# A change to a kernel

A Trainium2 kernel in raw Bass. Each change is traced through the code before it is run; then its result is given, and at the end why.

## The inputs

From the reference program:

~~~python
kernel_name = 'mk_conv_attn_hybrid_d2_conv_nchw256_r2_5ba38e'
~~~

The reference program's inputs, by name, type and shape:

~~~text
x: float32 [2, 128, 32, 32]
L0_conv_wq: float32 [128, 128]
L0_conv_bq: float32 [128]
L0_conv_wk: float32 [128, 128]
L0_conv_bk: float32 [128]
L0_conv_wv: float32 [128, 128]
L0_conv_bv: float32 [128]
L0_conv_gamma: float32 [128]
L0_conv_beta: float32 [128]
L1_attn_Wqkv: float32 [128, 3072]
L1_attn_bqkv: float32 [3072]
L1_attn_W0: float32 [1024, 128]
L1_attn_b0: float32 [128]
L1_ffn_Wr: float32 [128, 8]
L1_ffn_br: float32 [8]
L1_ffn_W1: float32 [8, 128, 256]
L1_ffn_b1: float32 [8, 256]
L1_ffn_W2: float32 [8, 256, 128]
L1_ffn_b2: float32 [8, 128]
L1_ffn_gamma: float32 [128]
L1_ffn_beta: float32 [128]
~~~

## The kernel

This version passes the check below. Parts that the changes do not touch are left out, as marked.

~~~python
from contextlib import ExitStack
import concourse.bass as bass
from concourse import mybir
F32 = mybir.dt.float32
BF16 = mybir.dt.bfloat16
F32R = mybir.dt.float32r
U32 = mybir.dt.uint32
ALU = mybir.AluOpType
ACT = mybir.ActivationFunctionType
AX_X = mybir.AxisListType.X
P = 128
NEG = -1.0e30
BIG = 3.0e38
BAND_KEYS = 362
def build(nc, t):
    x_in, out = t["x"], t["out"]
    B, C, H, W = x_in.shape
    HW = H * W
    N = B * HW
    assert C == P and W == 32 and B == 2
# ... lines 21 to 28 stand in the diff
    BUFS = 4
    D = C
    HEADS = t["L1_attn_Wqkv"].shape[1] // (3 * D)
    GROUP_AT = [0]
# ... lines 33 to 37 left out
    E = t["L1_ffn_Wr"].shape[1]
    FF = t["L1_ffn_W1"].shape[2]
    FC = FF // P
    TOPK = 2
    CAPACITY = float(-(-N * 1.25 // E))
    def segments(section, image):
        first_row = (2 * section + image) * HW
        pieces = []
        for r in range(3):
            lo, hi = GROUP_AT[r], GROUP_AT[r + 1]
# ... lines 48 to 55 left out
    with ctx:
        def sb(name, shape, dt=F32):
            return ctx.enter_context(nc.sbuf_tensor(name, shape, dt))
        def sem(name):
            return ctx.enter_context(nc.semaphore(name))
        ps = ctx.enter_context(nc.psum_tensor("ps", [P, 8 * 512], F32))
        def bank(n, lo=0, hi=512, rows=P):
            return ps[0:rows, n * 512 + lo:n * 512 + hi]
        def slot(n, lo=0, hi=1024):
            return ps[:, n * 1024 + lo:n * 1024 + hi]
        ident = sb("ident", [P, P])
        ident_b = sb("ident_b", [P, P], BF16)
# ... lines 68 to 73 stand in the diff
        conv_ws = sb("conv_ws", [P, 2, 3, C])
# ... lines 75 to 89 stand in the diff
        w2 = sb("w2", [P, E, FC, D])
        wr = sb("wr", [P, E])
        score_scale = sb("score_scale", [P, 1])
        br = sb("br", [1, E])
        xq = sb("xq", [P, N])
# ... lines 95 to 104 stand in the diff
        conv_o = conv_e[:, :, :].rearrange("p b n -> p (b n)")[:, 0:N]
        x1 = sb("x1", [P, N])
        ROWS = N // P
# ... lines 108 to 110 left out
        norm_eps = sb("norm_eps", [P, 1])
        st = sb("st", [P, 64])
        bn6 = sb("bn6", [P, 6, 6])
        table_probe = sb("table_probe", [P, 8])
        with ExitStack() as early:
            probs = early.enter_context(nc.sbuf_tensor("probs", [P, BUFS, KEYS], F32))
            probsT = early.enter_context(nc.sbuf_tensor("probsT", [P, BUFS, KEYS], F32))
            conv_q_hi = early.enter_context(nc.sbuf_tensor("conv_q_hi", [P, N], F32R))
            conv_q_lo = early.enter_context(nc.sbuf_tensor("conv_q_lo", [P, N], F32R))
        with ExitStack() as middle:
            kT_hi, kT_lo, qT_hi, qT_lo = (
                middle.enter_context(nc.sbuf_tensor(n, [P, 2, HW], F32R)) for n in ("kT_hi", "kT_lo", "qT_hi", "qT_lo"))
# ... lines 123 to 128 left out
        hid_lo = sb("hid_lo", [P, 2, FC, 512], F32R)
        w1_hi = sb("w1_hi", [P, 2, TOPK, FF], F32R)
        w1_lo = sb("w1_lo", [P, 2, TOPK, FF], F32R)
        negmax = sb("negmax", [P, BUFS])
        psums = sb("psums", [P, BUFS])
# ... lines 134 to 140 stand in the diff
        xn_hi = sb("xn_hi", [P, N], F32R)
        xn_lo = sb("xn_lo", [P, N], F32R)
        exps = sb("exps", [P, 2, HW], BF16)
# ... lines 144 to 173 left out
        top_i = sb("top_i", [P, 2, E], U32)
        b1s = sb("b1s", [P, 2, TOPK, FC])
        b2s = sb("b2s", [P, 2, TOPK])
        hid = conv_o[:, :].rearrange("p (n f c) -> p n f c", n=2, f=FC)
        tokens_out = xv[:, :, :].rearrange("p b n -> p (b n)")
# ... lines 179 to 199 stand in the diff
        vb_ps, vb_sb, vbT_ps, vbT_sb = (sem(n) for n in ("vb_ps", "vb_sb", "vbT_ps", "vbT_sb"))
        def ln_sems(k):
            return {n: sem(f"ln{k}_{n}") for n in (
                "mean", "centred", "square", "var", "sqrt", "rstd", "spread", "out")}
        LN = [ln_sems(k) for k in range(3)]
        hi_ready, k_split, q_full, q_split = (sem(n) for n in ("hi_ready", "k_split", "q_full", "q_split"))
        staged, job_ps, exp_done, tile_maxed, diag_saved = (sem(n) for n in (
            "w_head_staged", "job_ps", "exp_done", "tile_maxed", "diag_saved"))
        bq_ready = sem("bq_ready")
        a_exp, a_sum, a3_ready, aT_ps, aT_sb = (sem(n) for n in ("a_exp", "a_sum", "a3_ready", "aT_ps", "aT_sb"))
        xv_ready = sem("xv_ready")
        v_staged = [sem(f"v_staged{p}") for p in range(2)]
        ab_ps = [sem(f"ab_ps{b}") for b in range(2)]
        xs_sb = [sem(f"xs_sb{b}") for b in range(2)]
        xs_used = [sem(f"xs_used{b}") for b in range(2)]
        t1_ready, t1_beta = sem("t1_ready"), sem("t1_beta")
        mb_ready, lg_ps, r_in, r_exp = (sem(n) for n in ("mb_ready", "logits_ps", "r_in", "r_exp"))
        idx_ready, w1_ready, w2_ready = sem("idx_ready"), sem("w1_ready"), sem("w2_ready")
        h_ps, h_full, h_sb, h_lo, y_ps, u_ready = (sem(n) for n in (
            "h_ps", "h_full", "h_sb", "h_lo", "y_ps", "u_ready"))
        xn_hi_ready, xn_lo_ready = sem("xn_hi_ready"), sem("xn_lo_ready")
        out_ready = sem("out_ready")
        LN_PARTS = [((0, 1, 2, 3),), ((0, 1, 2, 3),), ((0, 1, 2), (3,))]
# ... lines 223 to 245 stand in the diff
                           ap=[list(start.ap[0]), [RUN, P // RUN], [RUN + 1, RUN]])
        THIRDS = ((0, 22, 0), (22, 43, 2), (43, 64, 1))
        def in_loop(eng, first, end, body, *tail):
            for i in range(first):
# ... lines 250 to 274 left out
        SLOTS = 4
        block = ctx.enter_context(nc.Block())
        @block.sync
# ... lines 278 to 297 stand in the diff
            sp.dma_start(wr[:, :], t["L1_ffn_Wr"]).then_inc(ffn_in, 16)
            sp.dma_start(br[:, :], t["L1_ffn_br"].rearrange("(a e) -> a e", a=1)).then_inc(ffn_in, 16)
            of = out.rearrange("b c h w -> c b (h w)")
            for n in range(4):
                sp.wait_ge(out_ready, n + 1)
                b, half = n // 2, n % 2
                sp.dma_start(of[:, b, half * 512:(half + 1) * 512],
                             conv_o[:, n * 512:(n + 1) * 512]).then_inc(out_sem, 16)
            sp.wait_ge(out_sem, 64)
        @block.gpsimd
        def _(pool):
            g = nc.gpsimd
            count = [0]
            def step(inst):
# ... lines 312 to 317 stand in the diff
            pool.wait_ge(ident_made, 1)
            g.tensor_copy(ident_b[:, :], ident[:, :]).then_inc(consts, 1)
            g.memset(ones[:, :], 1.0).then_inc(consts, 1)
            g.memset(mean_w[:, :], 1.0 / C).then_inc(consts, 1)
            gv = group_w[:, :].rearrange("p (g k) -> p g k", k=GN_SIZE)
# ... lines 323 to 332 stand in the diff
            g.affine_select(out=row_sel[:, :, :], in_=row_sel[:, :, :], compare_op=ALU.not_equal, fill=1.0,
                            base=0, pattern=[[-1, ROWS], [0, P]], channel_multiplier=1).then_inc(norm_consts, 1)
            step(g.memset(head_sel[:, :, :], 0.0))
            for part in range(3):
                inst = g.affine_select(out=head_sel[:, :, :], in_=head_sel[:, :, :], compare_op=ALU.not_equal,
                                       fill=1.0, base=-part * HEADS, pattern=[[-1, HEADS], [0, P]],
                                       channel_multiplier=1)
                if part < 2:
                    step(inst)
                else:
                    inst.then_inc(consts, 1)
# ... lines 344 to 355 stand in the diff
                src = wqkv[:, :, :, at_head(h)].rearrange("p j d o -> p j (d o)")
                g.tensor_copy(w_head[:, 0, :, :], src).then_inc(staged, 1)
                g.tensor_tensor(w_head[:, 1, :, :], src, score_scale[:, 0:1].broadcast_to([P, 3 * D])
                                .rearrange("p (j d) -> p j d", j=3), ALU.mult).then_inc(staged, 1)
            stage(0)
            pool.wait_ge(vb_sb, 1)
            for part, (src, rest) in enumerate(((vb, vb_rest), (vb_rest, vb), (vb, None))):
                for copy in range(3):
                    g.tensor_copy(vb3[:, :, part, copy, :], src[:, :, :]).then_inc(vb3_ready, 1)
# ... lines 365 to 367 left out
            def queries_remainder(b, count):
                pool.wait_ge(q_full, count * 3 + 3)
# ... lines 370 to 383 left out
                            pool.wait_ge(job_ps, PRE + h * PER_HEAD + tensor_jobs(False).index(("queries", 1, 0)) + 1)
# ... lines 385 to 401 left out
            for c in range(4):
                pool.wait_ge(xn_hi_ready, c + 1)
                at = slice(c * 512, (c + 1) * 512)
# ... lines 405 to 408 left out
            for b in range(2):
                for k in range(TOPK):
# ... lines 411 to 415 left out
                    g.tensor_tensor(w1_lo[:, b, k, :], chosen, w1_hi[:, b, k, :].bitcast(F32), ALU.subtract)\
                        .then_inc(w1_ready, 1)
        @block.scalar
# ... lines 419 to 447 stand in the diff
                a.activation(conv_q_hi[:, c * 512:(c + 1) * 512], bank(JOB_BANK["q", c]), ACT.Identity,
                             bias=conv_b[:, 0, c // 2:c // 2 + 1]).then_inc(q_sb, 1)
            def take_job(kind, c):
                if kind == "k":
# ... lines 452 to 454 left out
            act.wait_ge(cb_sb, 3)
            for kind, c in FIRST_JOBS:
                take_job(kind, c)
            for s in range(CONV_STEPS):
                n = conv_at(s, LAG_T)
                if n is not None:
                    act.wait_ge(ct_ps, n + 1)
                    a.copy(probsT[:, n % BUFS, :], bank(out_bank(n), 0, KEYS)).then_inc(ct_sb, 1)
                n = conv_at(s, 0)
                if n is not None:
                    act.wait_ge(cm_sb, n + 1)
                    a.activation(probs[:, n % BUFS, 0:BAND], probs[:, n % BUFS, 0:BAND], ACT.Exp,
                                 bias=negmax[:, n % BUFS:n % BUFS + 1], scale=-1.0,
                                 accum_out=psums[:, n % BUFS:n % BUFS + 1]).then_inc(ce_sb, 1)
                n = conv_at(s, LAG_V)
                if n is not None:
                    b, i = n // PER_IMAGE, n % PER_IMAGE
                    act.wait_ge(co_ps, n + 1)
                    if n == 0:
                        act.wait_ge(zeroed, 2)
# ... lines 475 to 480 stand in the diff
                for n in range(first, end):
                    act.wait_ge(f_T_ps, n + 1)
                    a.copy(wvT(n), bank(n)).then_inc(f_T_sb, 1)
            def take_folded(first, end):
                for n in range(first, end):
                    act.wait_ge(f_m_ps, n + 1)
                    a.copy(fold_flat[:, n * 512:(n + 1) * 512], bank(FOLD_AT[n])).then_inc(f_m_sb, 1)
            take_transposed(0, 2)
            act.wait_ge(bn_eps, 1)
            a.activation(st[:, 26:27], st[:, 26:27], ACT.Sqrt).then_inc(bn_root, 1)
# ... lines 491 to 493 left out
            for b in range(2):
                for lo, hi, _ in THIRDS:
                    a.activation(conv_e[:, b, lo * RUN:hi * RUN], conv_e[:, b, lo * RUN:hi * RUN], ACT.Relu,
                                 scale=st[:, 30:31], bias=st[:, 31:32]).then_inc(bn_relu, 1)
            take_transposed(4, FOLD_BANKS)
            def squares_of(k):
                for c in range(4):
                    act.wait_ge(LN[k]["centred"], c + 1)
                    a.activation(squares[:, c * 512:(c + 1) * 512], centred[:, c * 512:(c + 1) * 512],
                                 ACT.Square).then_inc(LN[k]["square"], 1)
# ... lines 504 to 514 left out
            def evacuate(kind, b, h, s, count):
                section = 1 if "keys" in kind else 0
                dst, bias = (kT_hi, bqkv) if section else (qT_hi, bqkv_q)
# ... lines 518 to 522 left out
                if section == 0:
                    for lo, hi, j, _ in groups(section, b):
                        a.activation(queries_full[:, lo:hi], slot(s, lo, hi), ACT.Identity,
                                     bias=bias[:, j, at_head(h)]).then_inc(q_full, 1)
# ... lines 527 to 571 left out
            def gelu(n):
                b, k = n // 4, n % 2
                act.wait_ge(w2_ready, 4 * (b * TOPK + k) + 1)
                for f in range(FC):
# ... lines 576 to 578 left out
                    a.activation(hid[:, n % 2, f, :], bank(2 * (n % 2) + f), ACT.Gelu,
                                 bias=b1s[:, b, k, f:f + 1]).then_inc(h_full, 1)
                for f in range(FC):
# ... lines 582 to 584 left out
                    a.copy(hid_hi[:, n % 2, f, :], hid[:, n % 2, f, :]).then_inc(h_sb, 1)
            def square(c):
                act.wait_ge(LN[2]["centred"], c + 1)
                a.activation(squares[:, c * 512:(c + 1) * 512], centred[:, c * 512:(c + 1) * 512],
                             ACT.Square).then_inc(LN[2]["square"], 1)
# ... lines 590 to 597 left out
            root(2, 1, 6)
        @block.tensor
# ... lines 600 to 644 stand in the diff
                project_job(*STEP_JOB[s])
            pe.wait_ge(mask_in, 16)
            pe.wait_ge(zeroed, 1)
            for s in range(CONV_STEPS):
# ... lines 649 to 670 stand in the diff
                    for k in range(3):
                        last = nc.tensor.transpose(bank(out_bank(n), k * P, (k + 1) * P),
                                                   probs[:, n % BUFS, k * P:(k + 1) * P], ident[:, :])
                    last.then_inc(ct_ps, 1)
# ... lines 675 to 688 stand in the diff
                                           ident[:, :])
                if n % 4 == 3:
                    last.then_inc(f_T_ps, 1)
            pe.wait_ge(w0_in, 16)
# ... lines 693 to 820 left out
            def values(h2):
                for p in range(2):
                    h = h2 * 2 + p
                    pe.wait_ge(v_staged[p], h2 * 2 + 2)
                    broadcast(h, p, 0)
                    if not (isinstance(h, int) and h == 0):
                        value_products(h - 1, 1 - p, 1)
                    broadcast(h, p, 1)
                    value_products(h, p, 0)
# ... lines 830 to 847 left out
            def hidden(n):
                b, half, k = n // 4, n // 2 % 2, n % 2
# ... lines 850 to 853 left out
                at = slice((n // 2) * 512, (n // 2 + 1) * 512)
                for f in range(FC):
                    of = slice(f * P, (f + 1) * P)
                    tgt = bank(2 * (n % 2) + f)
# ... lines 858 to 860 left out
            def outputs(n):
                b, half, k = n // 4, n // 2 % 2, n % 2
# ... lines 863 to 868 left out
                for f in range(FC):
                    tgt = bank(4 + c % 2)
# ... lines 871 to 899 left out
        def _(dve):
            v = nc.vector
            count = [0]
            def step(inst):
# ... lines 904 to 949 stand in the diff
                at = slice(c * 512, (c + 1) * 512)
# ... lines 951 to 960 stand in the diff
                dve.wait_ge(cx_sb, tiles)
                v.bn_stats(bn6[:, stats[0], :], conv_e[:, b, lo:hi]).then_inc(dve_step, 1)
                stats[0] += 1
                count[0] += 1
            def fold_sheared(b):
                dve.wait_ge(cx_sb, (b + 1) * PER_IMAGE)
# ... lines 967 to 973 stand in the diff
                if n is not None:
                    w = n % BUFS
                    if n >= BUFS:
                        dve.wait_ge(ct_ps, n - BUFS + 1)
                    dve.wait_ge(cs_ps, n + 1)
                    tgt = bank(score_bank(n), 0, BAND)
                    v.tensor_scalar(probs[:, w, 0:BAND], tgt, 0.0, -NEG, ALU.is_equal, ALU.mult).then_inc(cg_sb, 1)
# ... lines 981 to 985 left out
                if n is not None:
                    w = n % BUFS
                    dve.wait_ge(ce_sb, n + 1)
                    v.reciprocal(precip[:, w:w + 1], psums[:, w:w + 1]).then_inc(cr_sb, 1)
# ... lines 990 to 999 stand in the diff
                    channel_stats(0, 512, HW, PER_IMAGE)
            channel_stats(1, 256, 768, 14)
            channel_stats(1, 768, 896, 15)
            channel_stats(1, 896, HW, 16)
            fold_sheared(1)
            channel_stats(1, 0, 256, 16)
            dve.wait_ge(dve_step, count[0])
            step(v.bn_aggr(st[:, 24:26], bn6[:, :, :]))
            v.tensor_scalar(st[:, 26:27], st[:, 25:26], 1e-5, None, ALU.add).then_inc(bn_eps, 1)
            dve.wait_ge(bn_root, 1)
            step(v.reciprocal(st[:, 26:27], st[:, 26:27]))
            step(v.tensor_tensor(st[:, 30:31], st[:, 26:27], VEC["L0_conv_gamma"], ALU.mult))
            step(v.tensor_tensor(st[:, 27:28], st[:, 24:25], st[:, 30:31], ALU.mult))
            v.tensor_tensor(st[:, 31:32], VEC["L0_conv_beta"], st[:, 27:28], ALU.subtract).then_inc(bn_aff, 1)
# ... lines 1014 to 1031 left out
            def normalise(k, c, spread_bank, out_to, sums=None):
                dve.wait_ge(LN[k]["spread"], c + 1)
                at = slice(c * 512, (c + 1) * 512)
                if sums is None:
                    inst = v.tensor_tensor(out_to[:, at], centred[:, at], bank(spread_bank), ALU.mult)
                else:
                    inst = v.tensor_tensor_reduce(out=out_to[:, at], in0=bank(spread_bank), in1=centred[:, at],
# ... lines 1039 to 1048 left out
            def keys_remainder(b, h, s, count):
                dve.wait_ge(hi_ready, 6 if isinstance(count, int) and count == 0 else count * 6 + 3)
                for lo, hi, j, _ in groups(1, b):
                    inst = v.scalar_tensor_tensor(kT_lo[:, b, lo:hi], slot(s, lo, hi), bqkv[:, j, at_head(h)],
# ... lines 1053 to 1110 left out
                    v.scalar_tensor_tensor(t1[:, b * HW + r:(b + 1) * HW:3], slot(b, lo, hi), VEC["L1_attn_b0"],
                                           x1[:, b * HW + r:(b + 1) * HW:3], ALU.add, ALU.add)\
# ... lines 1113 to 1219 left out
def kernel(**inputs):
# ... lines 1221 to 1226 left out
    for name in _INS:
        a = np.ascontiguousarray(inputs[name])
        arrays[f"in_{name}"] = a
        tensors[name] = nc.dram_tensor(f"in_{name}", a.shape, mybir.dt.from_np(a.dtype), kind="ExternalInput").ap()
    tensors["out"] = nc.dram_tensor("out_0", inputs["x"].shape, F32, kind="ExternalOutput").ap()
    _, _, h, w = inputs["x"].shape
    hw = h * w
    place = np.arange(hw)
# ... lines 1235 to 1241 stand in the diff
    inside = (row >= 0) & (row < h) & (col >= 0) & (col < w)
# ... lines 1243 to 1251 stand in the diff
        "band": np.where(np.stack(pieces, axis=1), 0.0, -NEG).astype(ml_dtypes.bfloat16),
    }
    for name, a in layouts.items():
        arrays[f"laid_{name}"] = np.ascontiguousarray(a)
# ... lines 1256 to 1259 left out
~~~

## The check

Each version is built for the chip and then run in the instruction-level simulator with its race detector on. The run must end, and the outputs must be finite and agree with the reference within bounds. A version can fail by a data race, a semaphore race, a deadlock, NaN or inf, wrong values, a read of memory that it has not written, or a refusal by the build. The simulator fills memory that was never written with NaN and refuses most reads of bytes that still belong to an earlier tile.

## Change 1, to the kernel above

~~~diff
--- before.py
+++ after.py
@@ -21,8 +21,7 @@
     GN_SIZE = C // 32
     BAND = BAND_KEYS
     KEYS = 3 * P
-    BLOCKS = (HW - P + KEYS) // P
-    RING = BLOCKS * P
+    BLOCKS = HW // P
     RUN = 16
     LINES = HW // RUN
     SHEARED = HW + RUN * RUN
@@ -68,6 +67,7 @@
         ones = sb("ones", [P, P])
         mean_w = sb("mean_w", [P, P])
         group_w = sb("group_w", [P, P])
+        apart_w = sb("apart_w", [P, P])
         head_sel = sb("head_sel", [9 * HEADS, HEADS, P], BF16)
         x = sb("x", [P, N])
         conv_wT = sb("conv_wT", [P, 3, C])
@@ -75,15 +75,15 @@
         conv_b = sb("conv_b", [P, 3, 2])
         NVEC = 8
         NROWS = NVEC + E * FC + E
-        rows = sb("rows", [NROWS, P])
-        cols = sb("cols", [P, NROWS])
+        NCOLS = NROWS + 3 * HEADS
+        cols = sb("cols", [P, NCOLS])
         VEC = {n: cols[:, i:i + 1] for i, n in enumerate(
             ["L0_conv_bq", "L0_conv_bk", "L0_conv_bv", "L0_conv_gamma", "L0_conv_beta",
              "L1_attn_b0", "L1_ffn_gamma", "L1_ffn_beta"])}
         b1_all = cols[:, NVEC:NVEC + E * FC].rearrange("p (e f) -> p e f", f=FC)
         b2_all = cols[:, NVEC + E * FC:NROWS]
+        bqkv = cols[:, NROWS:NCOLS].rearrange("p (j h) -> p j h", j=3)
         wqkv = sb("wqkv", [P, 3, D, HEADS])
-        bqkv = sb("bqkv", [P, 3, HEADS])
         bqkv_q = sb("bqkv_q", [P, 3, HEADS])
         w0 = sb("w0", [P, HEADS, D])
         w1 = sb("w1", [P, E, FF])
@@ -95,10 +95,9 @@
         centred = xq
         with ExitStack() as conv_only:
             conv_k_hi, conv_k_lo = (
-                conv_only.enter_context(nc.sbuf_tensor(n, [P, 2, RING], F32R)) for n in ("conv_k_hi", "conv_k_lo"))
+                conv_only.enter_context(nc.sbuf_tensor(n, [P, 2, HW], F32R)) for n in ("conv_k_hi", "conv_k_lo"))
         squares = sb("squares", [P, N])
         xn = sb("xn", [P, N])
-        sb("rest_of_conv_k", [P, 4 * (RING - HW)])
         queries_full = xq[:, 0:HW]
         vtok = sb("vtok", [P, 2, BLOCKS, C])
         conv_e = sb("conv_e", [P, 2, SHEARED])
@@ -134,7 +133,7 @@
         precip = sb("precip", [P, BUFS])
         w_head = sb("w_head", [P, 2, 3, D])
         with ExitStack() as key_input:
-            xk = key_input.enter_context(nc.sbuf_tensor("xk", [P, 2, RING], F32))
+            xk = key_input.enter_context(nc.sbuf_tensor("xk", [P, 2, HW], F32))
         fold = sb("fold", [P, HEADS, 3, D])
         with ExitStack() as conv_mask:
             band = conv_mask.enter_context(nc.sbuf_tensor("band_sb", [P, PER_IMAGE, BAND], BF16))
@@ -179,21 +178,21 @@
         xq_in, xk_in = ([sem(f"{n}_landed{b}") for b in range(2)] for n in ("xq", "xk"))
         x_in_sem = sem("x_landed")
         mask_in = sem("mask_landed")
-        conv_w_in, rows_in, wqkv_in, w0_in, ffn_in = (sem(n) for n in (
-            "conv_w_landed", "rows_landed", "wqkv_landed", "w0_landed", "ffn_landed"))
+        conv_w_in, cols_in, wqkv_in, w0_in, ffn_in = (sem(n) for n in (
+            "conv_w_landed", "cols_landed", "wqkv_landed", "w0_landed", "ffn_landed"))
         out_sem = sem("out_stored")
         consts, ident_made = sem("consts"), sem("ident_made")
         pool_step, dve_step = sem("pool_step"), sem("dve_step")
-        gn_stats, gn_mean, gn_q, gn_var, gn_aff = (sem(n) for n in (
-            "gn_stats", "gn_mean", "gn_q", "gn_var", "gn_aff"))
+        gn_stats, gn_apart, gn_square, gn_var, gn_root, gn_rstd = (sem(n) for n in (
+            "gn_stats", "gn_apart", "gn_square", "gn_var", "gn_root", "gn_rstd"))
         ws_ready = [sem(f"ws_ready{b}") for b in range(2)]
-        cols_ps, cols_sb, cb_ps, cb_sb = (sem(n) for n in ("cols_ps", "cols_sb", "cb_ps", "cb_sb"))
+        cb_ps, cb_sb = (sem(n) for n in ("cb_ps", "cb_sb"))
         k_ps, k_sb, k_lo_sb, q_ps, q_sb, q_lo_sb, v_ps, v_sb = (sem(n) for n in (
             "k_ps", "k_sb", "k_lo_sb", "q_ps", "q_sb", "q_lo_sb", "v_ps", "v_sb"))
         zeroed, folded = sem("zeroed"), sem("folded")
         cs_ps, cg_sb, cm_sb, ce_sb, cr_sb, cn_sb, ct_ps, ct_sb, co_ps, cx_sb = (
             sem(n) for n in ("cs_ps", "cg_sb", "cm_sb", "ce_sb", "cr_sb", "cn_sb", "ct_ps", "ct_sb", "co_ps", "cx_sb"))
-        gn_eps, gn_root, bn_eps, bn_root = (sem(n) for n in ("gn_eps", "gn_root", "bn_eps", "bn_root"))
+        bn_eps, bn_root = (sem(n) for n in ("bn_eps", "bn_root"))
         bn_aff, bn_relu, x1_ready = sem("bn_aff"), sem("bn_relu"), sem("x1_ready")
         f_T_ps, f_T_sb, f_m_ps, f_m_sb = (sem(n) for n in ("fold_T_ps", "fold_T_sb", "fold_m_ps", "fold_m_sb"))
         vb3_ready, norm_consts = sem("vb3_ready"), sem("norm_consts")
@@ -223,23 +222,23 @@
         CONV_TILES = N // P
         LAG_T, LAG_V = 2, 3
         CONV_STEPS = CONV_TILES + LAG_V
-        K_CHUNKS, V_CHUNKS = -(-RING // 512), -(-BLOCKS // 4)
+        CHUNKS = HW // 512
         def score_bank(n):
             return n % 3
         def out_bank(n):
             return 3 + n % 3
         def conv_at(step, lag):
             return step - lag if 0 <= step - lag < CONV_TILES else None
-        def k_chunk(c):
-            lo = c % K_CHUNKS * 512
-            return c // K_CHUNKS, lo, min(lo + 512, RING)
-        def v_chunk(c):
-            lo = c % V_CHUNKS * 4
-            return c // V_CHUNKS, lo, min(lo + 4, BLOCKS)
-        FIRST_JOBS = (("k", 0), ("q", 0), ("k", 1), ("v", 0))
-        STEP_JOB = dict(enumerate((("q", 1), ("v", 1), ("k", 2), ("v", 2), ("k", 3), ("q", 2), ("k", 4), ("v", 3),
-                                   ("q", 3), ("v", 4), ("k", 5), ("v", 5))))
-        JOB_BANK = dict(zip(FIRST_JOBS, (6, 7, 5, 4))) | {job: 6 + s % 2 for s, job in STEP_JOB.items()}
+        def of_chunk(c):
+            return c // CHUNKS, c % CHUNKS * 512
+        def shift_at(b, j):
+            return bank((j - 1) % 3, 0, 1) if b == 0 else bank(4, j, j + 1)
+        FIRST_JOBS = (("k", 0), ("q", 0), ("k", 1))
+        STEP_JOB = {0: ("v", 0), 1: ("q", 1), 2: ("v", 1), 4: ("k", 2), 5: ("q", 2), 6: ("k", 3), 7: ("v", 2),
+                    9: ("q", 3), 10: ("v", 3)}
+        STEP_OF = {job: s for s, job in STEP_JOB.items()}
+        JOB_BANK = dict(zip(FIRST_JOBS, (6, 7, 5))) | {job: 6 + n % 2 for n, job in enumerate(STEP_JOB.values())}
+        PREVIOUS_IN_BANK = dict(zip(STEP_JOB.values(), FIRST_JOBS[:2] + tuple(STEP_JOB.values())))
         def sheared(b, i):
             start = conv_e[:, b, i * P:i * P + P]
             return bass.AP(tensor=start.tensor, offset=start.offset,
@@ -278,20 +277,12 @@
         def _(sp):
             for b in range(2):
                 sp.dma_start(xq[:, b * HW:(b + 1) * HW], t["x_queries"][:, b, :]).then_inc(xq_in[b], 16)
-            sp.dma_start(xk[:, 0, :], t["x_keys"][:, 0, :]).then_inc(xk_in[0], 16)
-            sp.dma_start(band[:, :, :], t["band"]).then_inc(mask_in, 16)
-            sp.dma_start(xk[:, 1, :], t["x_keys"][:, 1, :]).then_inc(xk_in[1], 16)
-            for i in range(0, NVEC, 2):
-                n = list(VEC)[i]
-                sp.dma_start(rows[i:i + 1, :], t[n].rearrange("(a c) -> a c", a=1)).then_inc(rows_in, 16)
-            sp.dma_start(bqkv[:, :, :],
-                         t["L1_attn_bqkv"].rearrange("(j d h) -> d j h", j=3, h=HEADS)).then_inc(wqkv_in, 16)
-            sp.wait_ge(conv_w_in, 16)
-            sp.wait_ge(rows_in, 16 * (NVEC + 2))
+                sp.dma_start(xk[:, b, :], t["x_keys"][:, b, :]).then_inc(xk_in[b], 16)
+            sp.wait_ge(xq_in[1], 16)
+            sp.dma_start(wqkv[:, :, :, :],
+                         t["L1_attn_Wqkv"].rearrange("c (j d h) -> c j d h", j=3, h=HEADS)).then_inc(wqkv_in, 16)
             sp.dma_start(x[:, :].rearrange("p (b n) -> p b n", b=2), x_in.rearrange("b c h w -> c b (h w)"))\
                 .then_inc(x_in_sem, 16)
-            sp.dma_start(wqkv[:, :, :, :],
-                         t["L1_attn_Wqkv"].rearrange("c (j d h) -> c j d h", j=3, h=HEADS)).then_inc(wqkv_in, 16)
             sp.dma_start(w1[:, :, :], t["L1_ffn_W1"].rearrange("e c f -> c e f")).then_inc(ffn_in, 16)
             sp.dma_start(w2[:, :, :, :],
                          t["L1_ffn_W2"].rearrange("e (g f) c -> f e g c", f=P)).then_inc(ffn_in, 16)
@@ -312,6 +303,7 @@
                 inst.then_inc(pool_step, 1)
                 count[0] += 1
                 pool.wait_ge(pool_step, count[0])
+            g.memset(norm_eps[:, :], 1e-5).then_inc(norm_consts, 1)
             step(g.memset(ident[:, :], 0.0))
             g.affine_select(out=ident[:, :], in_=ident[:, :], compare_op=ALU.not_equal, fill=1.0, base=0,
                             pattern=[[-1, P]], channel_multiplier=1).then_inc(ident_made, 1)
@@ -323,10 +315,9 @@
             step(g.memset(group_w[:, :], 1.0 / GN_SIZE))
             step(g.affine_select(out=gv, in_=gv, compare_op=ALU.is_ge, fill=0.0, base=0,
                                  pattern=[[-GN_SIZE, C // GN_SIZE], [0, GN_SIZE]], channel_multiplier=1))
-            g.affine_select(out=gv, in_=gv, compare_op=ALU.is_ge, fill=0.0, base=GN_SIZE - 1,
-                            pattern=[[GN_SIZE, C // GN_SIZE], [0, GN_SIZE]], channel_multiplier=-1)\
-                .then_inc(consts, 1)
-            g.memset(norm_eps[:, :], 1e-5).then_inc(norm_consts, 1)
+            step(g.affine_select(out=gv, in_=gv, compare_op=ALU.is_ge, fill=0.0, base=GN_SIZE - 1,
+                                 pattern=[[GN_SIZE, C // GN_SIZE], [0, GN_SIZE]], channel_multiplier=-1))
+            g.tensor_tensor(apart_w[:, :], ident[:, :], group_w[:, :], ALU.subtract).then_inc(consts, 1)
             step(g.memset(mean_window[:, :], 0.0))
             g.memset(mean_window[:, ROWS - 1:ROWS], 1.0 / C).then_inc(norm_consts, 1)
             step(g.memset(row_sel[:, :, :], 0.0))
@@ -344,12 +335,13 @@
             g.memset(probs[:, :, BAND:KEYS], 0.0).then_inc(zeroed, 1)
             g.memset(conv_e[:, :, :], 0.0).then_inc(zeroed, 1)
             pool.wait_ge(conv_w_in, 16)
-            pool.wait_ge(gn_aff, 1)
+            pool.wait_ge(gn_rstd, 4)
             g.tensor_scalar(conv_ws[:, 1, 1:3, :], conv_wT[:, 1:3, :], st[:, 23:24], 1.0, ALU.mult, ALU.mult)\
                 .then_inc(ws_ready[1], 1)
             g.tensor_scalar(conv_ws[:, 1, 0, :], conv_wT[:, 0, :], st[:, 23:24], -1.0, ALU.mult, ALU.mult)\
                 .then_inc(ws_ready[1], 1)
-            pool.wait_ge(wqkv_in, 32)
+            pool.wait_ge(cols_in, 16)
+            pool.wait_ge(wqkv_in, 16)
             step(g.memset(score_scale[:, :], SCORE_SCALE))
             g.tensor_scalar(bqkv_q[:, :, :], bqkv[:, :, :], SCORE_SCALE, None, ALU.mult).then_inc(bq_ready, 1)
             def stage(h):
@@ -419,29 +411,31 @@
         def _(act):
             a = nc.scalar
             act.dma_start(conv_wT[:, :, :], t["conv_wT"]).then_inc(conv_w_in, 16)
-            act.dma_start(rows[NVEC:NVEC + E * FC, :],
-                          t["L1_ffn_b1"].rearrange("e (g f) -> (e g) f", f=P)).then_inc(rows_in, 16)
-            act.dma_start(rows[NVEC + E * FC:NROWS, :], t["L1_ffn_b2"]).then_inc(rows_in, 16)
-            for i in range(1, NVEC, 2):
-                n = list(VEC)[i]
-                act.dma_start(rows[i:i + 1, :], t[n].rearrange("(a c) -> a c", a=1)).then_inc(rows_in, 16)
+            act.dma_start(cols[:, :], t["columns"]).then_inc(cols_in, 16)
+            act.dma_start(band[:, :, :], t["band"]).then_inc(mask_in, 16)
+            act.wait_ge(mask_in, 16)
             act.dma_start(w0[:, :, :], t["L1_attn_W0"].rearrange("(d h) c -> d h c", h=HEADS)).then_inc(w0_in, 16)
             probes = [0]
             def load_table(function):
                 n = probes[0]
                 probes[0] += 1
                 a.activation(table_probe[:, n:n + 1], ones[:, 0:1], function)
-            act.wait_ge(consts, 4)
+            act.wait_ge(consts, 2)
             load_table(ACT.Sqrt)
-            act.wait_ge(cols_ps, 1)
-            a.copy(cols[:, :], bank(1, 0, NROWS)).then_inc(cols_sb, 1)
-            act.wait_ge(gn_eps, 1)
-            a.activation(st[:, 22:24], st[:, 22:24], ACT.Sqrt).then_inc(gn_root, 1)
+            def group_root(b):
+                act.wait_ge(gn_apart, b + 1)
+                a.activation(st[:, 16 + b:17 + b], bank(3 + b, 0, 1), ACT.Square).then_inc(gn_square, 1)
+                act.wait_ge(gn_var, b + 1)
+                a.activation(st[:, 20 + b:21 + b], bank(3 + b, 2, 3), ACT.Sqrt, bias=norm_eps[:, :])\
+                    .then_inc(gn_root, 1)
+            act.wait_ge(norm_consts, 1)
+            group_root(0)
+            group_root(1)
             load_table(ACT.Exp)
             def take_keys(c):
-                b, lo, hi = k_chunk(c)
+                b, lo = of_chunk(c)
                 act.wait_ge(k_ps, c + 1)
-                a.activation(conv_k_hi[:, b, lo:hi], bank(JOB_BANK["k", c], 0, hi - lo), ACT.Identity,
+                a.activation(conv_k_hi[:, b, lo:lo + 512], bank(JOB_BANK["k", c]), ACT.Identity,
                              bias=conv_b[:, 1, b:b + 1]).then_inc(k_sb, 1)
             def take_queries(c):
                 act.wait_ge(q_ps, c + 1)
@@ -475,6 +469,8 @@
                     a.activation(sheared(b, i), bank(out_bank(n), KEYS, 512).rearrange("p (j r) -> p j r", r=RUN),
                                  ACT.Identity, bias=conv_b[:, 2, b:b + 1]).then_inc(cx_sb, 1)
                 if s in STEP_JOB:
+                    if STEP_JOB[s] == ("k", CHUNKS):
+                        act.wait_ge(cb_sb, 6)
                     take_job(*STEP_JOB[s])
             load_table(ACT.Sqrt)
             def take_transposed(first, end):
@@ -600,45 +596,57 @@
         def _(pe):
             mm = nc.tensor.matmul
             pe.wait_ge(ident_made, 1)
-            pe.wait_ge(rows_in, 16 * (NVEC + 2))
-            nc.tensor.transpose(bank(1, 0, NROWS), rows[:, :], ident[0:NROWS, 0:NROWS]).then_inc(cols_ps, 1)
             pe.wait_ge(consts, 4)
-            pe.wait_ge(gn_stats, 1)
-            mm(bank(2, 0, 2), group_w[:, :], st[:, 0:2], start=True, stop=True).then_inc(gn_mean, 1)
-            pe.wait_ge(gn_q, 1)
-            mm(bank(3, 0, 2), group_w[:, :], st[:, 8:10], start=True, stop=True).then_inc(gn_var, 1)
+            def group_apart(b):
+                pe.wait_ge(gn_stats, b + 1)
+                mm(bank(3 + b, 0, 1), apart_w[:, :], st[:, 4 + 2 * b:5 + 2 * b], start=True, stop=True)
+                mm(bank(3 + b, 1, 2), group_w[:, :], st[:, 4 + 2 * b:5 + 2 * b], start=True, stop=True)
+                mm(bank(3 + b, 2, 3), group_w[:, :], st[:, 5 + 2 * b:6 + 2 * b], start=True, stop=False)\
+                    .then_inc(gn_apart, 1)
+            def group_variance(b):
+                pe.wait_ge(gn_square, b + 1)
+                mm(bank(3 + b, 2, 3), group_w[:, :], st[:, 16 + b:17 + b], start=False, stop=True)\
+                    .then_inc(gn_var, 1)
+            def mean_shift(b, j):
+                mm(shift_at(b, j), conv_ws[:, b, j, :], st[:, 18 + b:19 + b],
+                   start=True, stop=True).then_inc(cb_ps, 1)
+            group_apart(0)
+            group_variance(0)
             pe.wait_ge(conv_w_in, 16)
-            pe.wait_ge(gn_aff, 1)
-            for j in range(3):
-                last = mm(bank(0, 2 * j, 2 * j + 2), conv_wT[:, j, :], st[:, 19:21], start=True, stop=True)
-            last.then_inc(cb_ps, 1)
             def project_job(kind, c):
                 to = JOB_BANK[kind, c]
                 if kind == "v":
-                    b, lo, hi = v_chunk(c)
-                    for k in range(lo, hi):
-                        last = mm(bank(to, (k - lo) * P, (k - lo + 1) * P), xk[:, b, k * P:(k + 1) * P],
+                    b, lo = of_chunk(c)
+                    for k in range(4):
+                        last = mm(bank(to, k * P, (k + 1) * P), xk[:, b, lo + k * P:lo + (k + 1) * P],
                                   conv_ws[:, b, 2, :], start=True, stop=True)
                     last.then_inc(v_ps, 1)
                 elif kind == "k":
-                    b, lo, hi = k_chunk(c)
-                    mm(bank(to, 0, hi - lo), conv_ws[:, b, 1, :], xk[:, b, lo:hi], start=True, stop=True)\
+                    b, lo = of_chunk(c)
+                    mm(bank(to), conv_ws[:, b, 1, :], xk[:, b, lo:lo + 512], start=True, stop=True)\
                         .then_inc(k_ps, 1)
                 else:
                     mm(bank(to), conv_ws[:, c // 2, 0, :], xq[:, c * 512:(c + 1) * 512], start=True, stop=True)\
                         .then_inc(q_ps, 1)
             def taken(kind, c):
                 pe.wait_ge({"k": k_lo_sb, "q": q_lo_sb, "v": v_sb}[kind], c + 1)
+            pe.wait_ge(ws_ready[0], 1)
+            mean_shift(0, 1)
+            pe.wait_ge(xk_in[0], 16)
+            project_job("k", 0)
             pe.wait_ge(ws_ready[0], 2)
-            pe.wait_ge(xk_in[0], 16)
-            pe.wait_ge(xq_in[0], 16)
-            for kind, c in FIRST_JOBS:
-                project_job(kind, c)
+            mean_shift(0, 0)
+            project_job("q", 0)
+            project_job("k", 1)
+            pe.wait_ge(ws_ready[0], 3)
+            mean_shift(0, 2)
+            group_apart(1)
+            group_variance(1)
             def step_job(s):
                 if s not in STEP_JOB:
                     return
-                taken(*(FIRST_JOBS[s] if s < 2 else STEP_JOB[s - 2]))
-                if STEP_JOB[s] == ("k", K_CHUNKS):
+                taken(*PREVIOUS_IN_BANK[STEP_JOB[s]])
+                if STEP_JOB[s] == ("k", CHUNKS):
                     pe.wait_ge(ws_ready[1], 2)
                     pe.wait_ge(xk_in[1], 16)
                     pe.wait_ge(xq_in[1], 16)
@@ -649,22 +657,28 @@
                 n = conv_at(s, 0)
                 if n is not None:
                     b, i = n // PER_IMAGE, n % PER_IMAGE
-                    taken("k", K_CHUNKS * b + (i * P + BAND - 1) // 512)
-                    taken("q", 2 * b + i // 4)
+                    taken("k", CHUNKS * b + min((i * P + BAND - 1) // 512, CHUNKS - 1))
+                    taken("q", CHUNKS * b + i // 4)
                     if n >= 3:
                         pe.wait_ge(cm_sb, n - 2)
-                    tgt = bank(score_bank(n), 0, BAND)
-                    q_at, k_at = slice(n * P, (n + 1) * P), slice(i * P, i * P + BAND)
-                    mm(tgt, conv_q_hi[:, q_at], conv_k_hi[:, b, k_at], start=True, stop=False)
-                    mm(tgt, conv_q_hi[:, q_at], conv_k_lo[:, b, k_at], start=False, stop=False)
-                    mm(tgt, conv_q_lo[:, q_at], conv_k_hi[:, b, k_at], start=False, stop=False)
-                    mm(tgt, ident_b[:, :], band[:, i, :], start=False, stop=True).then_inc(cs_ps, 1)
+                    q_at = slice(n * P, (n + 1) * P)
+                    first, split = i * P, min(BAND, HW - i * P)
+                    mm(bank(score_bank(n), 0, BAND), ident_b[:, :], band[:, i, :], start=True, stop=False)
+                    for queries, keys in ((conv_q_hi, conv_k_hi), (conv_q_hi, conv_k_lo), (conv_q_lo, conv_k_hi)):
+                        for lo, hi, key in ((0, split, first), (split, BAND, 0)):
+                            if lo < hi:
+                                last = mm(bank(score_bank(n), lo, hi), queries[:, q_at],
+                                          keys[:, b, key:key + hi - lo], start=False,
+                                          stop=queries is conv_q_lo, skip_group_check=True)
+                    last.then_inc(cs_ps, 1)
                 n = conv_at(s, LAG_T)
                 if n is not None:
                     if n >= 3:
                         pe.wait_ge(cx_sb, n - 2)
+                    if n == 0:
+                        pe.wait_ge(cb_sb, 3)
                     if n == 1:
-                        taken("v", 0)
+                        pe.wait_ge(cb_sb, 6)
                     if n == 2:
                         taken("k", 1)
                     pe.wait_ge(cn_sb, n + 1)
@@ -675,14 +689,18 @@
                 n = conv_at(s, LAG_V)
                 if n is not None:
                     b, i = n // PER_IMAGE, n % PER_IMAGE
-                    taken("v", V_CHUNKS * b + (i + 2) // 4)
+                    taken("v", CHUNKS * b + min((i + 2) // 4, CHUNKS - 1))
                     pe.wait_ge(ct_sb, n + 1)
                     for k in range(3):
-                        last = mm(bank(out_bank(n), KEYS, 512), vtok[:, b, i + k, :],
+                        last = mm(bank(out_bank(n), KEYS, 512), vtok[:, b, (i + k) % BLOCKS, :],
                                   probsT[:, n % BUFS, k * P:(k + 1) * P], start=(k == 0), stop=(k == 2))
                     last.then_inc(co_ps, 1)
                 step_job(s)
-            pe.wait_ge(wqkv_in, 32)
+                if s == 0:
+                    pe.wait_ge(ws_ready[1], 2)
+                    for j in (1, 0, 2):
+                        mean_shift(1, j)
+            pe.wait_ge(wqkv_in, 16)
             pe.wait_ge(cx_sb, N // P)
             for n in range(3 * HEADS):
                 last = nc.tensor.transpose(bank(n // 4, n % 4 * D, (n % 4 + 1) * D), wqkv[:, n % 3, :, n // 3],
@@ -904,46 +922,48 @@
                 inst.then_inc(dve_step, 1)
                 count[0] += 1
                 dve.wait_ge(dve_step, count[0])
-            for b in range(2):
+            def image_stats(b):
                 dve.wait_ge(xq_in[b], 16)
-                v.bn_stats(bn6[:, 2 * b, :], xq[:, b * HW:b * HW + 512]).then_inc(dve_step, 1)
-                v.bn_stats(bn6[:, 2 * b + 1, :], xq[:, b * HW + 512:(b + 1) * HW]).then_inc(dve_step, 1)
+                for half in range(2):
+                    at = b * HW + half * 512
+                    v.bn_stats(bn6[:, 2 * b + half, :], xq[:, at:at + 512]).then_inc(dve_step, 1)
                 count[0] += 2
-            dve.wait_ge(dve_step, count[0])
-            mv = st[:, 4:8].rearrange("p (b k) -> p b k", k=2)
-            for b in range(2):
-                v.bn_aggr(mv[:, b, :], bn6[:, 2 * b:2 * b + 2, :]).then_inc(dve_step, 1)
-            count[0] += 2
-            dve.wait_ge(dve_step, count[0])
-            v.tensor_copy(st[:, 0:2], mv[:, :, 0]).then_inc(gn_stats, 1)
-            v.tensor_copy(st[:, 2:4], mv[:, :, 1]).then_inc(gn_stats, 1)
-            dve.wait_ge(gn_mean, 1)
-            dve.wait_ge(gn_stats, 2)
-            step(v.tensor_copy(st[:, 16:18], bank(2, 0, 2)))
-            step(v.tensor_tensor(st[:, 10:12], st[:, 0:2], st[:, 16:18], ALU.subtract))
-            step(v.tensor_tensor(st[:, 12:14], st[:, 10:12], st[:, 10:12], ALU.mult))
-            v.tensor_tensor(st[:, 8:10], st[:, 12:14], st[:, 2:4], ALU.add).then_inc(gn_q, 1)
-            dve.wait_ge(gn_var, 1)
-            v.tensor_scalar(st[:, 22:24], bank(3, 0, 2), 1e-5, None, ALU.add).then_inc(gn_eps, 1)
-            dve.wait_ge(gn_root, 1)
-            step(v.reciprocal(st[:, 22:24], st[:, 22:24]))
-            v.scalar_tensor_tensor(st[:, 19:21], st[:, 16:18], -1.0, st[:, 22:24], ALU.mult, ALU.mult).then_inc(gn_aff, 1)
+                dve.wait_ge(dve_step, count[0])
+                v.bn_aggr(st[:, 4 + 2 * b:6 + 2 * b], bn6[:, 2 * b:2 * b + 2, :]).then_inc(gn_stats, 1)
+            def image_rstd(b):
+                dve.wait_ge(gn_var, b + 1)
+                v.tensor_copy(st[:, 18 + b:19 + b], bank(3 + b, 1, 2)).then_inc(gn_rstd, 1)
+                dve.wait_ge(gn_root, b + 1)
+                v.reciprocal(st[:, 22 + b:23 + b], st[:, 20 + b:21 + b]).then_inc(gn_rstd, 1)
+            def shift_bias(b, j):
+                dve.wait_ge(cb_ps, (1, 0, 2).index(j) + 1 if b == 0 else 6)
+                if j == 0:
+                    inst = v.tensor_scalar(conv_b[:, 0, b:b + 1], shift_at(b, 0), VEC["L0_conv_bq"], -1.0,
+                                           ALU.add, ALU.mult)
+                else:
+                    inst = v.tensor_scalar(conv_b[:, j, b:b + 1], shift_at(b, j), -1.0,
+                                           VEC[("L0_conv_bq", "L0_conv_bk", "L0_conv_bv")[j]], ALU.mult, ALU.add)
+                inst.then_inc(cb_sb, 1)
+            image_stats(0)
+            image_rstd(0)
+            dve.wait_ge(gn_rstd, 2)
             dve.wait_ge(conv_w_in, 16)
-            v.tensor_scalar(conv_ws[:, 0, 1:3, :], conv_wT[:, 1:3, :], st[:, 22:23], None, ALU.mult)\
-                .then_inc(ws_ready[0], 1)
-            v.tensor_scalar(conv_ws[:, 0, 0, :], conv_wT[:, 0, :], st[:, 22:23], -1.0, ALU.mult, ALU.mult)\
-                .then_inc(ws_ready[0], 1)
-            dve.wait_ge(cols_sb, 1)
-            dve.wait_ge(cb_ps, 1)
-            v.tensor_scalar(conv_b[:, 0, :], bank(0, 0, 2), VEC["L0_conv_bq"], -1.0, ALU.add, ALU.mult).then_inc(cb_sb, 1)
-            v.tensor_scalar(conv_b[:, 1, :], bank(0, 2, 4), VEC["L0_conv_bk"], None, ALU.add).then_inc(cb_sb, 1)
-            v.tensor_scalar(conv_b[:, 2, :], bank(0, 4, 6), VEC["L0_conv_bv"], None, ALU.add).then_inc(cb_sb, 1)
+            for j, sign in ((1, 1.0), (0, -1.0), (2, 1.0)):
+                v.tensor_scalar(conv_ws[:, 0, j, :], conv_wT[:, j, :], st[:, 22:23], sign, ALU.mult, ALU.mult)\
+                    .then_inc(ws_ready[0], 1)
+            dve.wait_ge(cols_in, 16)
+            shift_bias(0, 1)
+            shift_bias(0, 0)
+            image_stats(1)
+            shift_bias(0, 2)
+            image_rstd(1)
             dve.wait_ge(cb_sb, 3)
             def keys_lo(c):
-                b, lo, hi = k_chunk(c)
+                b, lo = of_chunk(c)
                 dve.wait_ge(k_sb, c + 1)
-                v.scalar_tensor_tensor(conv_k_lo[:, b, lo:hi], bank(JOB_BANK["k", c], 0, hi - lo),
-                                       conv_b[:, 1, b:b + 1], conv_k_hi[:, b, lo:hi].bitcast(F32),
+                at = slice(lo, lo + 512)
+                v.scalar_tensor_tensor(conv_k_lo[:, b, at], bank(JOB_BANK["k", c]),
+                                       conv_b[:, 1, b:b + 1], conv_k_hi[:, b, at].bitcast(F32),
                                        ALU.add, ALU.subtract).then_inc(k_lo_sb, 1)
             def queries_lo(c):
                 dve.wait_ge(q_sb, c + 1)
@@ -951,10 +971,10 @@
                 v.scalar_tensor_tensor(conv_q_lo[:, at], bank(JOB_BANK["q", c]), conv_b[:, 0, c // 2:c // 2 + 1],
                                        conv_q_hi[:, at].bitcast(F32), ALU.add, ALU.subtract).then_inc(q_lo_sb, 1)
             def values_of(c):
-                b, lo, hi = v_chunk(c)
+                b, lo = c // CHUNKS, c % CHUNKS * 4
                 dve.wait_ge(v_ps, c + 1)
-                v.tensor_copy(vtok[:, b, lo:hi, :].rearrange("p n c -> p (n c)"),
-                              bank(JOB_BANK["v", c], 0, (hi - lo) * P)).then_inc(v_sb, 1)
+                v.tensor_copy(vtok[:, b, lo:lo + 4, :].rearrange("p n c -> p (n c)"), bank(JOB_BANK["v", c]))\
+                    .then_inc(v_sb, 1)
             take_job = {"k": keys_lo, "q": queries_lo, "v": values_of}
             stats = [0]
             def channel_stats(b, lo, hi, tiles):
@@ -967,7 +987,7 @@
                 v.tensor_tensor(conv_e[:, b, 0:SHEARED - HW], conv_e[:, b, 0:SHEARED - HW], conv_e[:, b, HW:SHEARED],
                                 ALU.add).then_inc(folded, 1)
                 dve.wait_ge(folded, b + 1)
-            for kind, c in FIRST_JOBS[:3]:
+            for kind, c in FIRST_JOBS:
                 take_job[kind](c)
             for s in range(CONV_STEPS):
                 n = conv_at(s, 0)
@@ -990,10 +1010,12 @@
                     dve.wait_ge(cr_sb, n + 1)
                     v.tensor_scalar(probs[:, w, 0:BAND], probs[:, w, 0:BAND], precip[:, w:w + 1], None, ALU.mult)\
                         .then_inc(cn_sb, 1)
-                if s == 0:
-                    take_job["v"](0)
-                if s in STEP_JOB:
-                    take_job[STEP_JOB[s][0]](STEP_JOB[s][1])
+                if s == 1:
+                    for j in (1, 0, 2):
+                        shift_bias(1, j)
+                    dve.wait_ge(cb_sb, 6)
+                if s - 1 in STEP_JOB:
+                    take_job[STEP_JOB[s - 1][0]](STEP_JOB[s - 1][1])
                 if s == PER_IMAGE + LAG_V:
                     fold_sheared(0)
                     channel_stats(0, 0, 512, PER_IMAGE)
@@ -1235,7 +1257,7 @@
     of_query = (48 * (place // 16) + 49 * (place % 16)) % hw
     turned = np.empty(hw, dtype=np.int64)
     turned[-21 * 49 * place % hw] = place
-    of_key = turned[(342 + np.arange(10 * 128)) % hw]
+    of_key = turned[(342 + np.arange(hw)) % hw]
     pair = np.arange(hw * 49)
     row = pair // 49 // w + pair % 49 // 7 - 3
     col = pair // 49 % w + pair % 49 % 7 - 3
@@ -1243,9 +1265,15 @@
     near = np.zeros((hw, hw), dtype=bool)
     near[pair[inside] % hw, (row * w + col)[inside]] = True
     near = near[of_query]
-    pieces = [near[i * 128:(i + 1) * 128, of_key[i * 128:i * 128 + BAND_KEYS]] for i in range(hw // 128)]
+    pieces = [near[i * 128:(i + 1) * 128, of_key[(i * 128 + np.arange(BAND_KEYS)) % hw]] for i in range(hw // 128)]
     assert sum(piece.sum() for piece in pieces) == near.sum() == inside.sum()
+    heads = inputs["L1_attn_Wqkv"].shape[1] // (3 * 128)
+    vectors = [inputs[n][None] for n in ("L0_conv_bq", "L0_conv_bk", "L0_conv_bv", "L0_conv_gamma", "L0_conv_beta",
+                                         "L1_attn_b0", "L1_ffn_gamma", "L1_ffn_beta")]
+    vectors += [inputs["L1_ffn_b1"].reshape(-1, 128), inputs["L1_ffn_b2"],
+                inputs["L1_attn_bqkv"].reshape(3, 128, heads).transpose(0, 2, 1).reshape(-1, 128)]
     layouts = {
+        "columns": np.concatenate(vectors).T,
         "x_queries": inputs["x"].reshape(2, 128, hw)[:, :, of_query].transpose(1, 0, 2),
         "x_keys": inputs["x"].reshape(2, 128, hw)[:, :, of_key].transpose(1, 0, 2),
         "conv_wT": np.stack([inputs[f"L0_conv_{n}"].T for n in ("wq", "wk", "wv")], axis=1),
~~~

### Trace

1. Hunks in order.
- `BLOCKS` = 8, `RING` gone; new `apart_w`; `cols` [128, NCOLS] holds `bqkv`; `rows` gone.
- `conv_k_hi/lo`, `xk` shrink to HW; `rest_of_conv_k` gone.
- Semaphores: `cols_in`, `gn_apart`, `gn_square`, `gn_rstd` new; `gn_eps`, `cols_ps/sb` gone.
- `CHUNKS` = 2, `shift_at`, new job tables.
- SP and ACT DMAs reordered; `wqkv_in` ends at 16.
- Pool: `norm_eps` first, `apart_w`, waits `gn_rstd` 4.
- ACT: `consts` 2, `group_root`, `cb_sb` 6.
- PE: group statistics in banks 3, 4; `mean_shift`; scores wrap; band matmul first.
- DVE: `image_stats`, `image_rstd`, `shift_bias`; jobs taken one step late.
- Host: `columns`, keys modulo hw.

2. Tables. JOB_BANK: k0 6, q0 7, k1 5; v0 6, q1 7, v1 6, k2 7, q2 6, k3 7, v2 6, q3 7, v3 6. PREVIOUS_IN_BANK: v0←k0, q1←q0, v1←v0, k2←q1, q2←v1, k3←k2, v2←q2, q3←k3, v3←v2. Each pair shares a bank. `shift_at(0, j)`: j=1 bank 0, j=0 bank 2, j=2 bank 1; image 1 uses bank 4 columns 0..2.

3. Early Pool constants. `consts` order: `ident_b` 1, `ones` 2, `mean_w` 3, `apart_w` 4. The Trainium skill, GPSIMD Engine Reference, says an instruction completes when all eight cores are done and each core takes instructions in turn, so 2 covers `ones` and 4 covers `apart_w`. `apart_w` reads `group_w` after a `step` wait, and `ident` after `pool.wait_ge(ident_made, 1)`. `norm_consts` 1 is the `norm_eps` memset, Pool's first instruction. Closed.

4. Does the order of waits form a cycle?
- DVE `image_stats(0)` → `gn_stats` 1 → PE `gn_apart` 1 → ACT Square → PE `gn_var` 1 → DVE copy and ACT Sqrt → `gn_rstd` 2 → `ws_ready[0]` 1..3.
- PE `mean_shift` gives `cb_ps` 1 (j=1), 2 (j=0), 3 (j=2), matching `(1, 0, 2).index(j) + 1`. DVE `shift_bias(0,1)`, `(0,0)`, then `gn_stats` 2; PE `group_apart(1)` follows; ACT is in `group_root(1)` with nothing blocking ahead. `gn_rstd` 4 frees Pool; the `ws_ready[1]` 2 wait at PE step 0 is met.
- Step 0: PE scores 0 need `k_lo_sb` 1, `q_lo_sb` 1, from FIRST_JOBS. v0, then `cb_ps` 4..6.
- Step 1: scores 1 take k chunk (128+361)//512 = 0. DVE `shift_bias(1, ·)` waits `cb_ps` 6, then takes v0.
- Step 2: i=2, 617//512 = 1, k1 taken. `step_job(2)` needs `v_sb` 1 (DVE step 1, which needs only scores 1).
- Step 3: values n=0 need v0. Step 4: scores 4 need q1 (DVE step 2). Step 5: values n=2 need v chunk 1 (DVE step 3).
- Step 8: k2 (DVE 5), q2 (DVE 6). Step 10: k3 (DVE 7). Step 11: v2 (DVE 8). Step 12: q3 (DVE 10). Step 13: v3 (DVE 11).
Every take comes at an earlier DVE step than the PE wait. No cycle.

5. Bank 3 during statistics: can two engines meet there? The Trainium skill, PSUM — Partial Sum Buffer, says any two of PE, ACT, DVE on one bank and quadrant at once collide, reads against reads and disjoint columns included.
- ACT Square reads `bank(3+b, 0, 1)` after `gn_apart`, which rides on the third matmul; matmuls complete in order. PE's next write there waits `gn_square`. Ordered.
- After `gn_var` b+1: ACT runs `a.activation(st[:, 20+b...], bank(3 + b, 2, 3), ACT.Sqrt, ...)`, and DVE runs `v.tensor_copy(st[:, 18+b...], bank(3 + b, 1, 2))`. Both wait on `gn_var` at the same value only. DVE's `dve.wait_ge(gn_root, b + 1)` stands after the copy, and ACT waits on nothing from DVE between. Both reads cover all 128 partitions of bank 3.
For b=0 both engines are parked on `gn_var` 1 and are released by the same increment. This is an unordered ACT read and DVE read of one bank: a bank conflict. It repeats in bank 4 for b=1, where DVE may arrive later but is still unordered.

6. Written bits in bank 3. Three `start=True` matmuls go to columns 0, 1, 2; the last clears the bits and sets column 2; `group_variance` adds there with no start between in that bank. Result: group mean of variances plus group mean of squared (mean − group mean). Right.

7. Later users of banks 0..5.
- Scores 0 write bank 0, last read by `shift_bias(0,1)`; `k_lo_sb` 1 comes after `dve.wait_ge(cb_sb, 3)`, which also covers banks 1 and 2.
- `mean_shift(1, ·)` writes bank 4, read by ACT Sqrt and the DVE copy; `ws_ready[1]` ← `gn_rstd` 4 ← `gn_root` 2 covers both, and `st[:, 19]`.
- Transposes n=0 to bank 3: image 0 reads precede `ws_ready[0]`. n=1 to bank 4 waits `cb_sb` 6. n=2 to bank 5 waits `taken("k", 1)`.
- ACT `take_keys(0)` on bank 6 precedes DVE `keys_lo` through `k_sb`.
All of these are held by a named wait.

8. Bias signs. `conv_ws[.,0]` = −rstd·Wq, so shift0 = −rstd·Wq·μ. True q bias is bq − rstd·Wq·μ = bq + shift0; negated gives −(shift0 + bq), as written. For k, v: −shift + b. `conv_b[:, ·, 1]` is read by ACT after `cb_sb` 6 at step 4, before q2 and tile 8; DVE waits `cb_sb` 6 at step 1. `xq` image 0 reaches PE through `gn_stats` 1.

9. Wrapped scores. i=5: first 640, split min(362, 384) = 362, one piece. i=6: split 256, keys 768:1024 and 0:106. i=7: split 128, keys 896:1024 and 0:234. The band matmul starts the bank and sets columns 0:362; the rest add. The k chunk is clamped to 1, covering both. `(i + k) % 8` gives v blocks 7, 0, 1 for i=7, with `v_sb` at 2b+2. The host mask uses the same modulo. Summation order changes: band first; a zero band leaves unmasked scores alike. Whether `skip_group_check` with two stops is accepted is not in printed lines.

10. DMAs. `columns` rows: 8 vectors, E·FC, E, 3·HEADS ordered (j h), matching `bqkv`. `cols_in` is waited by DVE before `VEC` and by Pool before `bqkv`; ACT inherits it through `cb_sb`. Each semaphore waited at 16 has one DMA. `squares` and `xn` fill 16 KiB, the size of the two shrunken key tensors (2×2×1024×4), so removing `rest_of_conv_k` keeps the layout. Space shrinks overall apart from 512 B for `apart_w`.

11. Weighing. No deadlock, and the arithmetic holds. The first fault met is step 5: ACT's Sqrt on `bank(3, 2, 3)` and DVE's copy from `bank(3, 1, 2)`, both released by `gn_var` 1 with nothing ordering them, at the start of the run. The doubt is whether the race detector counts two reads in different columns of one bank; if not, the version should pass. The forecast is a PSUM bank conflict.

Verdict before the run: it fails with a data race (chance of passing: 36 in 100).

### Result

The version failed with a data race.

~~~text
PsumBankConflict: PSUM bank conflict (core 0): Activation READ(ps) and the earlier DVE READ(ps) both use PSUM bank 3, partitions 0-31, and nothing orders them: the earlier instruction is DVE instruction #4 and engine Activation is only synchronized with DVE instructions through #3.
Prior Instruction I-2454 : DVE TensorCopy wait:S[gn_var]>=1 out=[dt.float32@st_set+18:[[64, 128], [1, 1]]] in=[dt.float32@ps_set+1537:[[4096, 128], [1, 1]]]  update:S[gn_rstd]++1
Current Instruction I-369 : ACT Activation wait:S[gn_var]>=1 out=[dt.float32@st_set+20:[[64, 128], [1, 1]]] in=[dt.float32@ps_set+1538:[[4096, 128], [1, 1]], dt.float32@norm_eps_set:[[1, 128], [1, 1]], 1, 0] func=ActivationFunctionType.Sqrt  update:S[gn_root]++1
~~~

## Trying a fix

Step 5 found this. The message's columns `ps+1537` and `ps+1538` are `bank(3, 1, 2)`, which the DVE copy reads, and `bank(3, 2, 3)`, which ACT's Sqrt reads; each waits only for `gn_var` 1. One read must wait for the other, in bank 4 too.

~~~diff
--- before.py
+++ after.py
@@ -933,6 +933,6 @@
             def image_rstd(b):
                 dve.wait_ge(gn_var, b + 1)
+                dve.wait_ge(gn_root, b + 1)
                 v.tensor_copy(st[:, 18 + b:19 + b], bank(3 + b, 1, 2)).then_inc(gn_rstd, 1)
-                dve.wait_ge(gn_root, b + 1)
                 v.reciprocal(st[:, 22 + b:23 + b], st[:, 20 + b:21 + b]).then_inc(gn_rstd, 1)
             def shift_bias(b, j):
~~~

The copy now starts after the Sqrt's `gn_root` increment, for `b` 0 and 1, so banks 3 and 4 have one reader at a time. ACT needs nothing from that copy to reach the Sqrt, so no cycle forms, and `gn_rstd` still ends at 4. The counts and banks of the later steps recount clean. The remaining risk is a fault hidden behind the first, in the wrapped scores or in left-out lines. Chance of passing: 82 in 100.

The patched version stopped with an error in the simulator.

~~~text
RuntimeError: Attempt to read from psum tensor ps but that data is in the middle of an accumulation group. 
~~~

### A second try, on top of the first

The first fault is gone: the race report is no longer raised, and an accumulation-group fault shows. The message names only `ps`, with no bank or reader. In the change, `group_apart` leaves column 2 of `bank(3 + b)` open with `start=True, stop=False`; `gn_apart` releases ACT's Square on column 0 of that bank, yet `group_variance` closes the group only after `gn_square`. That read is inside an open group if groups go by bank. The opening matmul belongs after the Square. The same slip is possible in the scores: the band matmul opens columns 0 to 362 with `stop=False`, and only matmuls with `skip_group_check=True`, in two pieces for `i` 6 and 7, are left to close it. Closing it on the band matmul keeps the written bits, so the later products still add.

~~~diff
--- before.py
+++ after.py
@@ -601,9 +601,9 @@
                 pe.wait_ge(gn_stats, b + 1)
                 mm(bank(3 + b, 0, 1), apart_w[:, :], st[:, 4 + 2 * b:5 + 2 * b], start=True, stop=True)
-                mm(bank(3 + b, 1, 2), group_w[:, :], st[:, 4 + 2 * b:5 + 2 * b], start=True, stop=True)
-                mm(bank(3 + b, 2, 3), group_w[:, :], st[:, 5 + 2 * b:6 + 2 * b], start=True, stop=False)\
+                mm(bank(3 + b, 1, 2), group_w[:, :], st[:, 4 + 2 * b:5 + 2 * b], start=True, stop=True)\
                     .then_inc(gn_apart, 1)
             def group_variance(b):
                 pe.wait_ge(gn_square, b + 1)
+                mm(bank(3 + b, 2, 3), group_w[:, :], st[:, 5 + 2 * b:6 + 2 * b], start=True, stop=False)
                 mm(bank(3 + b, 2, 3), group_w[:, :], st[:, 16 + b:17 + b], start=False, stop=True)\
                     .then_inc(gn_var, 1)
@@ -664,5 +664,5 @@
                     q_at = slice(n * P, (n + 1) * P)
                     first, split = i * P, min(BAND, HW - i * P)
-                    mm(bank(score_bank(n), 0, BAND), ident_b[:, :], band[:, i, :], start=True, stop=False)
+                    mm(bank(score_bank(n), 0, BAND), ident_b[:, :], band[:, i, :], start=True, stop=True)
                     for queries, keys in ((conv_q_hi, conv_k_hi), (conv_q_hi, conv_k_lo), (conv_q_lo, conv_k_hi)):
                         for lo, hi, key in ((0, split, first), (split, BAND, 0)):
~~~

Square now reads a bank with no open group, and both variance matmuls run back to back before `gn_var`, with the same sum; `start=True` on column 2 keeps the data of column 1. The score group is closed whichever way the skipped checks are kept, and `cs_ps` still rides on the last product. The risk is that matmuls with `stop=False` after a closed group count as reopening it, or that a left-out line holds another open group. Chance of passing: 75 in 100.

The patched version passed the check.

The passing run confirms that the bank conflict and the group error are both gone; it was not run on a chip. The patch cures the conflict and gives up the overlap of the DVE copy with ACT's `Sqrt`. The first variance product, which came before the `Square` through `gn_apart`, now comes after it through `gn_square`. The `group_apart` and band hunks were tested together. The band hunk changes a flag and no order. No further place to mend shows in the printed lines.

## Why change 1 failed

The rule that decides the first fault comes from the Trainium skill, PSUM — Partial Sum Buffer: two engines on one bank × quadrant collide, two reads of disjoint columns included. A chip is harmed whenever the two reads overlap in time: it raises a collision error and the reads can return wrong data (not run). Before the change, DVE alone read the statistics banks and `Sqrt` read `st` in SBUF.

The second fault is the simulator's group rule: `ps` may not be read while the group that holds the data is open. In the first run the `Square` beside the open column 2 had already passed when `Sqrt` was reported, which leaves a read of the scores. The same skill page says that hardware allows a synchronised read in the middle of a group and that setting `last_mm` has no observable effect. So nothing shown makes this second fault one of the chip, and the band's `stop=True` leaves the products as they were.

The trace in hindsight. Step 5 decided the first fault. Step 4 is false in one phrase: "DVE step 1, which needs only scores 1". That step also waits on `cb_ps` 6, `cb_sb` 6 and `v_ps` 1. PE step 0 gives `cb_ps` 6 and `v_ps` 1, and DVE's own `shift_bias` gives `cb_sb` 6, so the finding of no cycle stands, as the patched version's run bears out.

The doubt in step 11 is settled: the detector counts two reads in different columns of one bank. Its clause "if not, the version should pass" is false: with the two reads ordered by the first patch, the version still stopped with the group error. Step 6 followed the written bits rightly but did not ask whether a bank may be read while its variance group is open. Step 9's doubt about two stops is settled: the patched version builds and runs with the same two stops, after a band matmul that now closes its own group. Step 4 rested partly on left-out DVE and ACT lines.

To carry over. When a change lets ACT and DVE both read small results straight from PSUM after the same PE semaphore value, check the bank of each read. Different columns of one bank × quadrant still need a wait between the two engines, or separate banks, and the same holds for any two of PE, ACT and DVE, reading or writing. For the simulator, check too that the accumulation group that holds the data is closed where a result is read.
